# A change to a kernel

A Trainium2 kernel in raw Bass. Each change is traced through the code before it is run; then its result is given, and at the end why.

## The inputs

From the reference program:

~~~python
kernel_name = 'mk_seq_postln_d2_jaxref_r8_9fff14'
~~~

The reference program's inputs, by name, type and shape:

~~~text
L0_attn_q: float32 [2, 1024, 128]
L0_attn_Wq: float32 [128, 128]
L0_attn_Wk: float32 [128, 128]
L0_attn_Wv: float32 [128, 128]
L0_attn_Wo: float32 [128, 128]
L0_attn_gamma: float32 [16]
L0_ffn_gate_w: float32 [64, 128]
L0_ffn_gate_bias: float32 [64]
L0_ffn_Wg: float32 [64, 88, 128]
L0_ffn_Wu: float32 [64, 88, 128]
L0_ffn_Wd: float32 [64, 128, 88]
L0_ffn_Sg: float32 [176, 128]
L0_ffn_Su: float32 [176, 128]
L0_ffn_Sd: float32 [128, 176]
L1_attn_W_q: float32 [128, 128]
L1_attn_W_k: float32 [128, 128]
L1_attn_W_v: float32 [128, 128]
L1_attn_W_o: float32 [128, 128]
L1_attn_W_down_kv: float32 [128, 32]
L1_attn_W_up_k: float32 [32, 128]
L1_attn_W_up_v: float32 [32, 128]
L1_ffn_Wfc_s: float32 [128, 512]
L1_ffn_bfc_s: float32 [512]
L1_ffn_Wproj_s: float32 [512, 128]
L1_ffn_bproj_s: float32 [128]
L1_ffn_Wr: float32 [128, 8]
L1_ffn_Wfc: float32 [8, 128, 512]
L1_ffn_bfc: float32 [8, 512]
L1_ffn_Wproj: float32 [8, 512, 128]
L1_ffn_bproj: float32 [8, 128]
~~~

## The kernel

This version passes the check below. Parts that the changes do not touch are left out, as marked.

~~~python
from contextlib import ExitStack
import numpy as np
import concourse.bass as bass
from concourse import mybir
F32 = mybir.dt.float32
F32R = mybir.dt.float32r
BF16 = mybir.dt.bfloat16
ALU = mybir.AluOpType
ACT = mybir.ActivationFunctionType
AX = mybir.AxisListType
B, S, E = 2, 1024, 128
TOK = B * S
# ... lines 13 to 20 left out
NG = TOK // GW
# ... lines 22 to 28 left out
ROUTED_SCALE = 2.5
CH0 = NE0 * I0 // P
SHI = 2 * I0
CHS = -(-SHI // P)
DL = 32
DECAY = 0.01
NE1, HID = 8, 512
CH1 = HID // P
class Sems:
    def __init__(self, nc, ctx):
        self.nc, self.ctx = nc, ctx
    def __call__(self, name):
        return self.ctx.enter_context(self.nc.semaphore(name))
def wait(eng, sem, value):
    if not isinstance(value, int) or value > 0:
        eng.wait_ge(sem, value)
def sbuf(nc, ctx):
    return lambda name, shape, dt: ctx.enter_context(nc.sbuf_tensor(name, shape, dt))
def psum(nc, ctx):
    return lambda name, width=GW: ctx.enter_context(nc.psum_tensor(name, [P, width], F32))
class SharedL0:
    LOADS = (3 + 3 + 2) * 16
    STORES = 2 * (NPART + NPART + 2 + 2) * 16
    def __init__(self, nc, ctx, QS, KS, QN, KN):
        sb, sem = sbuf(nc, ctx), Sems(nc, ctx)
        self.QS, self.KS, self.QN, self.KN = QS, KS, QN, KN
        self.QP = [sb(f"a0_QP{s}", [PAIRS + 6, HQ, S], BF16) for s in range(2)]
        self.KP = [sb(f"a0_KP{s}", [PAIRS + 6, HQ, S], BF16) for s in range(2)]
        self.part = sb("p0_part", [P, 2, NPART, TOK], BF16)
        self.npart = sb("p0_npart", [2 * 32, NPART, TOK], BF16)
        self.WV, self.gam = sb("a0_WV", [P, P], F32), sb("a0_gam", [P, H], F32)
        self.stored = [sem(f"p0_stored{b}") for b in range(B)]
        self.pack_loaded = [sem(f"pack_loaded{s}") for s in range(2)]
        self.ones_loaded, self.ahead_loaded = sem("ones_loaded"), sem("ahead_loaded")
    def load_ahead(self, sp, wv, gamma, ones):
        sp.dma_start(self.WV[:], wv).then_inc(self.ahead_loaded, 16)
        sp.dma_start(self.gam[:], gamma.partition_broadcast(P)).then_inc(self.ahead_loaded, 16)
        for s in range(2):
            for rows in (self.QP[s][PAIRS + 3:PAIRS + 6], self.KP[s][PAIRS:PAIRS + 3]):
                sp.dma_start(rows.rearrange("p j t -> p (j t)"), ones[0, 0:HQ * S].partition_broadcast(3)).then_inc(self.ones_loaded, 16)
    def store_part(self, sp, g, m, i):
        at = slice(g * GW, (g + 1) * GW)
        dst, copies = ((self.QS, NPART), (self.KS, NPART + 2))[m]
        for copy in range(i, copies, NPART):
            sp.dma_start(dst[:, copy, :, at], self.part[:, m, i, at]).then_inc(self.stored[g // 2], 16)
    def store_norms(self, sp, g):
        at = slice(g * GW, (g + 1) * GW)
        sp.dma_start(self.QN[:, :, at], self.npart[0:H, :, at]).then_inc(self.stored[g // 2], 16)
        sp.dma_start(self.KN[:, :, at], self.npart[32:32 + H, :, at]).then_inc(self.stored[g // 2], 16)
# ... lines 78 to 82 left out
            rows = slice(r, PAIRS, NPART)
            sp.dma_start(self.QP[s][rows], self.QS[heads, :, :, tok].rearrange("h i d t -> (i d) h t")).then_inc(got, 16)
            sp.dma_start(self.KP[s][rows], self.KS[heads, r:r + 3, :, tok].rearrange("h i d t -> (i d) h t")).then_inc(got, 16)
        sp.dma_start(self.QP[s][PAIRS:PAIRS + 3], self.QN[heads, :, tok].rearrange("h i t -> i h t")).then_inc(got, 16)
        sp.dma_start(self.KP[s][PAIRS + 3:PAIRS + 6], self.KN[heads, :, tok].rearrange("h i t -> i h t")).then_inc(got, 16)
def project_l0(nc, X, shared, a, consts):
    ROWS = 32
    with ExitStack() as ctx:
        sb, pb, sem = sbuf(nc, ctx), psum(nc, ctx), Sems(nc, ctx)
        Wq, Wk = sb("p0_Wq", [P, P], F32), sb("p0_Wk", [P, P], F32)
        Hs = sb("p0_Hs", [P, ROWS], F32)
        square = sb("p0_square", [P, 2, TOK], F32)
        k2 = sb("p0_k2", [P, TOK], F32)
        rest = sb("p0_rest", [P, 2, TOK], F32)
        part, npart = shared.part, shared.npart
        nrest = sb("p0_nrest", [2 * ROWS, TOK], F32)
        psQ, psK, psN = ([pb(f"p0_{n}{s}") for s in range(2)] for n in ("psQ", "psK", "psN"))
        (loaded, proj_ready, squared, k2_done, norm_ready, part1, rest_done, part2, part3, norm_step, norm3, consts_loaded) = (
            sem(f"p0_{n}") for n in ("loaded", "proj_ready", "squared", "k2_done", "norm_ready", "part1", "rest_done",
                                     "part2", "part3", "norm_step", "norm3", "consts_loaded"))
        rest_loaded = sem("x_rest_loaded")
        def grp(g):
            return slice(g * GW, (g + 1) * GW)
        with nc.Block() as block:
            @block.sync
            def _(sp):
                sp.dma_start(Wq[:], a["wq0"]).then_inc(loaded, 16)
                sp.dma_start(X[:, grp(0)], a["xT"][:, grp(0)]).then_inc(loaded, 16)
                sp.dma_start(Wk[:], a["wk0"]).then_inc(loaded, 16)
                sp.dma_start(Hs[:], a["head_sum"]).then_inc(loaded, 16)
                sp.dma_start(X[:, GW:], a["xT"][:, GW:]).then_inc(rest_loaded, 16)
                for n, tile in consts.items():
                    sp.dma_start(tile[:], a[n]).then_inc(consts_loaded, 16)
                shared.load_ahead(sp, a["wv0"], a["gamma"], a["ones16"])
                for g in range(2):
                    for m in range(2):
                        for i, written in enumerate((part1, part2, part3)):
                            sp.wait_ge(written, g * 2 + m + 1)
                            shared.store_part(sp, g, m, i)
                    sp.wait_ge(norm_step, g * 3 + 3)
                    sp.wait_ge(norm3, g + 1)
                    shared.store_norms(sp, g)
                sp.wait_ge(consts_loaded, len(consts) * 16)
                sp.wait_ge(shared.stored[0], shared.STORES)
                shared.load(sp, 0)
            @block.tensor
            def _(pe):
                pe.wait_ge(loaded, 64)
                def project(g):
                    if g == 1:
                        pe.wait_ge(rest_loaded, 16)
                    if g >= 2:
                        pe.wait_ge(squared, (g - 1) * 2)
                        pe.wait_ge(part1, (g - 1) * 2)
                        pe.wait_ge(rest_done, (g - 1) * 2)
                    nc.tensor.matmul(psQ[g % 2][:], Wq[:], X[:, grp(g)], start=True, stop=True).then_inc(proj_ready, 1)
                    nc.tensor.matmul(psK[g % 2][:], Wk[:], X[:, grp(g)], start=True, stop=True).then_inc(proj_ready, 1)
                project(0)
                for g in range(NG):
                    if g + 1 < NG:
                        project(g + 1)
                    if g >= 2:
                        pe.wait_ge(norm_step, (g - 2) * 3 + 2)
                    for m in range(2):
                        pe.wait_ge(squared, g * 2 + m + 1)
                        nc.tensor.matmul(psN[g % 2][m * ROWS:(m + 1) * ROWS, :], Hs[:], square[:, m, grp(g)],
                                         start=True, stop=True).then_inc(norm_ready, 1)
            @block.scalar
            def _(act):
                for g in range(NG):
                    for m, ps in enumerate((psQ, psK)):
                        act.wait_ge(proj_ready, g * 2 + m + 1)
                        nc.scalar.activation(part[:, m, 0, grp(g)], ps[g % 2][:], ACT.Copy, scale=(1.0, -2.0)[m]).then_inc(part1, 1)
                        nc.scalar.activation(square[:, m, grp(g)], ps[g % 2][:], ACT.Square).then_inc(squared, 1)
                    for m in range(2):
                        act.wait_ge(rest_done, g * 2 + m + 1)
                        nc.scalar.activation(part[:, m, 1, grp(g)], rest[:, m, grp(g)], ACT.Copy).then_inc(part2, 1)
            @block.vector
            def _(dve):
                for g in range(NG):
                    dve.wait_ge(squared, g * 2 + 1)
                    nc.vector.tensor_tensor(rest[:, 0, grp(g)], psQ[g % 2][:], part[:, 0, 0, grp(g)], ALU.subtract).then_inc(rest_done, 1)
                    dve.wait_ge(squared, g * 2 + 2)
                    nc.vector.tensor_scalar(k2[:, grp(g)], psK[g % 2][:], -2.0, None, ALU.mult).then_inc(k2_done, 1)
                    dve.wait_ge(k2_done, g + 1)
                    nc.vector.tensor_tensor(rest[:, 1, grp(g)], k2[:, grp(g)], part[:, 1, 0, grp(g)], ALU.subtract).then_inc(rest_done, 1)
                    dve.wait_ge(norm_ready, g * 2 + 2)
                    norm = psN[g % 2][0:2 * ROWS, :]
                    nc.vector.tensor_copy(npart[:, 0, grp(g)], norm).then_inc(norm_step, 1)
                    dve.wait_ge(norm_step, g * 3 + 1)
                    nc.vector.tensor_tensor(nrest[:, grp(g)], norm, npart[:, 0, grp(g)], ALU.subtract).then_inc(norm_step, 1)
                    dve.wait_ge(norm_step, g * 3 + 2)
                    nc.vector.tensor_copy(npart[:, 1, grp(g)], nrest[:, grp(g)]).then_inc(norm_step, 1)
            @block.gpsimd
            def _(pool):
                for g in range(NG):
                    for m in range(2):
                        pool.wait_ge(part2, g * 2 + m + 1)
                        nc.gpsimd.tensor_tensor(part[:, m, 2, grp(g)], rest[:, m, grp(g)], part[:, m, 1, grp(g)],
# ... lines 182 to 187 stand in the diff
def pieces(a, b, cut=GW):
    while a < b:
        e = min(b, (a // cut + 1) * cut)
        yield a, e
        a = e
def attention_l0(nc, X, shared, OC, kept, load_ahead, consts, C, output, centred):
# ... lines 194 to 196 left out
    QP, KP, WV = shared.QP, shared.KP, shared.WV
    pack_loaded = shared.pack_loaded
    with ExitStack() as ctx:
        sb, pb, sem = sbuf(nc, ctx), psum(nc, ctx), Sems(nc, ctx)
        V = sb("a0_V", [P, B * KB, P], F32)
        PR = [sb(f"a0_PR{T}", [P, HQ, S], F32) for T in range(NT)]
        OALL = sb("a0_OALL", [P, 2, S], F32)
        ng, lo, hi = (sb(f"a0_{n}", [P, H], F32) for n in ("ng", "lo", "hi"))
        ring = C + [pb("a0_ring2", S)]
        OUT = pb("a0_OUT", S)
        gamma_ready, out_clear, ring_filled, ring_read, clamped, masked, pv_done, out_read = (
            sem(n) for n in ("gamma_ready", "out_clear", "ring_filled", "ring_read", "clamped", "masked", "pv_done", "out_read"))
        def step(it, T, j):
            return VALUES + it * STEPS + T * HQ + j
        with nc.Block() as block:
            @block.sync
            def _(sp):
                def keep(it):
                    b, q = it // NQUAD, it % NQUAD
                    sp.wait_ge(out_read, it + 1)
                    for j in range(HQ):
                        rows = slice((q * HQ + j) * HD, (q * HQ + j + 1) * HD)
                        sp.dma_start(OC[rows, b * S:(b + 1) * S], OALL[j * HP:j * HP + HD, it % 2, :]).then_inc(kept[it % 2], 16)
                shared.load(sp, 1)
                for g in range(2, NG):
                    for m in range(2):
                        for i in range(NPART):
                            shared.store_part(sp, g, m, i)
                    shared.store_norms(sp, g)
                load_ahead(sp)
                for it in range(2, NIT):
                    sp.wait_ge(ring_read, step(it - 1, 0, 0))
                    if it == NQUAD:
                        sp.wait_ge(shared.stored[1], shared.STORES)
                    shared.load(sp, it)
# ... lines 232 to 245 left out
            def _(pe):
# ... lines 247 to 259 left out
                def scores(it, T, j):
                    n, s = step(it, T, j), it % 2
                    if T == 0 and j == 0:
                        pe.wait_ge(pack_loaded[s], (it // 2 + 1) * shared.LOADS)
# ... lines 264 to 289 left out
                pe.wait_ge(shared.ahead_loaded, 32)
# ... lines 291 to 294 left out
                pe.wait_ge(shared.ones_loaded, 64)
# ... lines 296 to 299 left out
                for it in range(NIT):
                    for T in range(NT):
                        for j in range(HQ):
# ... lines 303 to 307 left out
                            if it == NIT - 1 and T == NT - 1 and j == 0:
                                pe.wait_ge(ring_read, step(NIT, 0, 0))
# ... lines 310 to 313 left out
                for n in range(2):
                    pe.wait_ge(kept[n], (NIT // 2 - n) * HQ * 16)
# ... lines 316 to 327 left out
            def _(act):
                for b in range(B):
                    act.wait_ge(ring_filled, b + 1)
                    nc.scalar.activation(V[:, b * KB:(b + 1) * KB].rearrange("p n c -> p (n c)"), ring[b][:], ACT.Copy).then_inc(ring_read, 1)
                for b in range(B):
                    act.wait_ge(ring_filled, B + b + 1)
                    nc.scalar.activation(X[:, b * S:(b + 1) * S], ring[(B + b) % RING][:], ACT.Copy).then_inc(ring_read, 1)
# ... lines 335 to 346 left out
            def _(dve):
                nc.vector.memset(OUT[:], 0.0).then_inc(out_clear, 1)
                dve.wait_ge(shared.ahead_loaded, 32)
                nc.vector.tensor_scalar(ng[:], shared.gam[:], -1.0 / float(np.sqrt(HD)), None, ALU.mult).then_inc(gamma_ready, 1)
                nc.vector.tensor_scalar(lo[:], shared.gam[:], 0.0, None, ALU.is_lt).then_inc(gamma_ready, 1)
                dve.wait_ge(gamma_ready, 2)
                nc.vector.tensor_scalar(hi[:], lo[:], 3.0e38, 1.0, ALU.mult, ALU.add).then_inc(gamma_ready, 1)
# ... lines 354 to 374 left out
class Norm:
    def __init__(self, nc, consts, signals, turn, X, Q, CS, dev_of, inv_of, C, S):
        self.nc, self.consts, self.X, self.base = nc, consts, X, turn * NG
        self.Q, self.CS, self.dev_of, self.inv_of, self.C, self.S = Q, CS, dev_of, inv_of, C, S
        self.centred, self.squared, self.variances, self.kept, self.dev, self.inv, self.spread, self.done = (
            signals[n] for n in ("centred", "squared", "variance", "kept", "dev", "inv", "spread", "done"))
# ... lines 381 to 388 left out
    def keep(self, dve, g):
        dve.wait_ge(self.squared, self.base + g + 1)
        self.nc.vector.tensor_copy(self.CS[g][:], self.C[g][:]).then_inc(self.kept, 1)
    def keep_with_input(self, dve, g):
        dve.wait_ge(self.centred, self.base + g + 1)
        self.nc.vector.tensor_tensor(self.CS[g][:], self.C[g][:], self.of_x(g), ALU.add).then_inc(self.kept, 1)
    def square_kept(self, act, g):
        act.wait_ge(self.kept, self.base + g + 1)
        self.nc.scalar.activation(self.Q[g][:], self.CS[g][:], ACT.Square).then_inc(self.squared, 1)
    def variance(self, pe, g):
        pe.wait_ge(self.squared, self.base + g + 1)
# ... lines 400 to 406 left out
    def invert(self, dve, g):
        dve.wait_ge(self.dev, self.base + g + 1)
        self.nc.vector.reciprocal(self.inv_of[:, g], self.dev_of[:, g]).then_inc(self.inv, 1)
# ... lines 410 to 415 left out
    def rescale(self, dve, g):
        dve.wait_ge(self.spread, self.base + g + 1)
        dve.wait_ge(self.kept, self.base + g + 1)
        self.nc.vector.tensor_tensor(self.of_x(g), self.CS[g][:], self.S[g][:], ALU.mult).then_inc(self.done, 1)
# ... lines 420 to 423 left out
def normalise(nc, name, X, consts, signals, turn, C, update=None, load_ahead=None, ahead=None):
    with ExitStack() as ctx:
        sb, pb = sbuf(nc, ctx), psum(nc, ctx)
        Q, CS = ([sb(f"{name}_{n}{g}", [P, GW], F32) for g in range(NG)] for n in ("Q", "CS"))
# ... lines 428 to 484 left out
class OutputProduct:
    def __init__(self, nc, ctx, name, consts, OC, turned_weights, centred_weights):
        sem = Sems(nc, ctx)
        self.nc, self.consts, self.OC, self.blocks = nc, consts, OC, 2
        self.turned_weights, self.centred_weights = turned_weights, centred_weights
        self.loaded, self.weights_centred, self.weights_kept = (sem(f"wo{name}_{n}") for n in ("loaded", "centred", "kept"))
    loads = 1
    def load(self, sp, src):
        sp.dma_start(self.turned_weights[:, 0:self.blocks], src).then_inc(self.loaded, 16)
    def centre_weights(self, pe, bank):
        pe.wait_ge(self.loaded, self.loads * 16)
# ... lines 496 to 498 left out
    def keep_weights(self, act, bank):
        act.wait_ge(self.weights_centred, 1)
        self.nc.scalar.activation(self.centred_weights[:, 0:self.blocks].rearrange("p n c -> p (n c)"), bank[:, 0:self.blocks * P], ACT.Copy)\
# ... lines 502 to 507 left out
class OutputProductL1(OutputProduct):
    def __init__(self, nc, ctx, consts, OC, turned_weights, centred_weights, last, spread):
        super().__init__(nc, ctx, "1", consts, OC, turned_weights, centred_weights)
        self.last, self.spread = last, spread
    loads = 2
    def load(self, sp, src, spread):
        super().load(sp, src)
        sp.dma_start(self.spread[:], spread).then_inc(self.loaded, 16)
# ... lines 516 to 519 left out
NT_TOK = TOK // P
NSLOT, NRAW = 8, 4
TG0 = NT_TOK // NG
class AheadMoeL0:
    FIRST = 3
    def __init__(self, nc, ctx, X, a):
        sb, sem = sbuf(nc, ctx), Sems(nc, ctx)
        self.nc, self.X, self.a = nc, X, a
        self.W, self.bias = sb("r0_W", [P, NE0], F32), sb("r0_bias", [P, NE0], F32)
        self.tri = sb("r0_tri", [P, NGRP + 1, NGRP], F32)
        self.scores = sb("r0_scores", [P, NT_TOK, NE0], F32)
        self.XH, self.XL = sb("e0_XH", [P, TOK], F32R), sb("e0_XL", [P, TOK], F32R)
        self.RAW = [sb(f"e0_RAW{s}", [P, 3, P], F32) for s in range(NRAW)]
# ... lines 533 to 540 stand in the diff
        sp.dma_start(self.bias[:], self.a["gate_bias"].partition_broadcast(P)).then_inc(self.loaded, 16)
        sp.dma_start(self.tri[:], self.a["earlier"].partition_broadcast(P)).then_inc(self.loaded, 16)
        for c in range(1, NRAW):
            self.load_chunk(sp, c)
    def load_chunk(self, sp, c):
        if c >= NRAW:
            self.await_low(sp, c - NRAW)
        if NRAW <= c < NRAW + CHS:
            sp.wait_ge(self.down_done, (c - NRAW + 1) * NG)
        sp.dma_start(self.RAW[c % NRAW][:], self.a["w_chunks"][c]).then_inc(self.w_loaded[c % NRAW], 16)
# ... lines 551 to 565 stand in the diff
            eng.wait_ge(self.w_low_pool, c + 1)
        else:
            eng.wait_ge(self.w_low_dve, c - NSLOT + 1)
    def logits_of(self, pe, g, norm, bank):
        if g == 0:
            pe.wait_ge(self.loaded, 48)
# ... lines 572 to 576 left out
        last.then_inc(self.logits, 1)
    def scores_of(self, act, g, bank):
        act.wait_ge(self.logits, g + 1)
        self.nc.scalar.activation(self.scores[:, g * TG0:(g + 1) * TG0].rearrange("p t e -> p (t e)"), bank[:, 0:TG0 * NE0],
                                  ACT.Sigmoid).then_inc(self.scored, 1)
    def high_of_x(self, act, g, norm):
        at = slice(g * GW, (g + 1) * GW)
        norm.await_done(act, g)
        self.nc.scalar.activation(self.XH[:, at], self.X[:, at], ACT.Copy).then_inc(self.x_high, 1)
    def low_of_x(self, pool, g):
        at = slice(g * GW, (g + 1) * GW)
        pool.wait_ge(self.x_high, g + 1)
        self.nc.gpsimd.tensor_tensor(self.XL[:, at], self.X[:, at], self.XH[:, at].bitcast(F32), ALU.subtract).then_inc(self.x_split, 1)
# ... lines 590 to 596 stand in the diff
    NSH = CHS * NG
    NCH = CHS + CH0
    N = NCH * NG
    CATCH_UP = 8
    FIRST_WEIGHED = NSH + BEHIND
# ... lines 602 to 604 left out
        return min(N, n - BEHIND + 1 + min(BEHIND - 2, (n - FIRST_WEIGHED) // CATCH_UP))
    def weighed(n):
        return range(weighed_by(n - 1), weighed_by(n))
    def segments(c):
        r0 = (c - CHS) * P
# ... lines 610 to 616 stand in the diff
        return sum(on_pool(m) for m in range(NSH, n + 1))
    XH, XL, RAW, WH, WL, sc = ahead.XH, ahead.XL, ahead.RAW, ahead.WH, ahead.WL, ahead.scores
    with ExitStack() as ctx:
        sb, pb, sem = sbuf(nc, ctx), psum(nc, ctx), Sems(nc, ctx)
        ROUTE = [sb(f"e0_ROUTE{s}", [P, TOK], F32) for s in range(NR)]
# ... lines 622 to 626 left out
        RT = sb("r0_RT", [NE0, TOK], F32)
        top = sb("r0_top", [P, NT_TOK, 8], F32)
        den = sb("r0_den", [P, NT_TOK], F32)
        best, low_best, second, ranks, below = (sb(f"r0_{n}", [P, NT_TOK, NGRP], F32) for n in ("best", "low", "second", "ranks", "below"))
        ch, t1 = (Y[:, n * NT_TOK * NE0:(n + 1) * NT_TOK * NE0].rearrange("p (t e) -> p t e", e=NE0) for n in range(2))
        t2 = last_outputs[:].rearrange("p h c -> p (h c)").rearrange("p (t e) -> p t e", e=NE0)
# ... lines 633 to 639 stand in the diff
        norm = Norm(nc, consts, signals, 1, X, T[16:20], T[20:24], dev_of, inv_of, banks, acc)
# ... lines 641 to 647 stand in the diff
            @block.sync
            def _(sp):
                def load_route(c):
                    if c >= CHS + NR:
                        sp.wait_ge(h_ready, (c - NR - CHS + 1) * NG)
                    for e, p0, p1 in segments(c):
                        sp.dma_start(ROUTE[c % NR][p0:p1], routing[e].partition_broadcast(p1 - p0))\
                            .then_inc(route_loaded[c % NR], 16)
                for c in range(NRAW, NSLOT + NRAW):
# ... lines 657 to 665 stand in the diff
                        ahead.load_chunk(sp, n // NG + 1 + NRAW)
                    for m in weighed(n):
                        if m % NG == NG - 1 and m // NG + NR < NCH:
                            load_route(m // NG + NR)
                load_ahead(sp)
            @block.gpsimd
            def _(pool):
                def low(n):
# ... lines 674 to 684 stand in the diff
            @block.tensor
            def _(pe):
                def product(ps, s, i, g):
                    nc.tensor.matmul(ps[:], WH[s][:, i, :], XH[:, grp(g)], start=True, stop=False)
                    nc.tensor.matmul(ps[:], WH[s][:, i, :], XL[:, grp(g)], start=False, stop=False)
# ... lines 690 to 698 stand in the diff
                def down_shared(n):
                    pe.wait_ge(mul_done, n + 1)
                    nc.tensor.matmul(acc[n % NG][:], RAW[n // NG][:, 2, :], T[n % NTR][:], start=(n < NG), stop=True,
                                     skip_group_check=True).then_inc(down_done, 1)
                def down(n):
                    s, g = n // NG % NSLOT, n % NG
# ... lines 705 to 708 left out
                    for w, h in ((WH, HH), (WL, HH), (WH, HL)):
                        last = nc.tensor.matmul(acc[g][:], w[s][:, 2, :], h[n % NH][:], start=False, stop=True, skip_group_check=True)
                    last.then_inc(down_done, 1)
                for n in range(N):
                    s, g = n // NG % NSLOT, n % NG
                    if n == TURN:
                        turn_weights()
                    if n < NG:
                        pe.wait_ge(ahead.x_split, g + 1)
                    if g == 0:
                        ahead.await_low(pe, n // NG)
                    if n >= 2:
                        pe.wait_ge(silu_done, n - 1)
                    if TURN <= n < TURN + 2:
                        pe.wait_ge(kept, 2 * (n - TURN + 1))
                    product(psG[n % 2], s, 0, g).then_inc(gate_ready, 1)
                    if n >= 2:
                        pe.wait_ge(mul_done, n - 1)
                    product(psU[n % 2], s, 1, g).then_inc(up_ready, 1)
# ... lines 728 to 733 left out
                pe.wait_ge(silu_done, N)
                pe.wait_ge(mul_done, N)
# ... lines 736 to 743 left out
            def _(act):
                def silu(n):
                    act.wait_ge(gate_ready, n + 1)
                    if n >= 2:
                        act.wait_ge(mul_done, n - 1)
                    nc.scalar.activation(SG[n % 2][:], psG[n % 2][:], ACT.Silu).then_inc(silu_done, 1)
                def high(n):
                    act.wait_ge(h_ready, n - NSH + 1)
                    if n - NH >= NSH:
                        act.wait_ge(down_done, n - NH + 1)
                    nc.scalar.activation(HH[n % NH][:], T[n % NTR][:], ACT.Copy).then_inc(high_done, 1)
                for n in range(N + LAG):
                    if n == TURN:
                        for g in range(NG):
                            act.wait_ge(turned, g + 1)
                            nc.scalar.activation(RT[:, grp(g)], banks[g][0:NE0, :], ACT.Copy).then_inc(kept, 1)
                    if n < N:
# ... lines 761 to 766 stand in the diff
                for g in range(NG):
                    norm.deviation(act, g)
            @block.vector
            def _(dve):
                v = nc.vector
                links, products = [0], [0]
                def product(n):
                    dve.wait_ge(up_ready, n + 1)
                    dve.wait_ge(silu_done, n + 1)
                    if NTR <= n < NTR + NSH:
                        dve.wait_ge(down_done, n - NTR + 1)
                    elif n >= NTR and on_pool(n - NTR):
                        dve.wait_ge(low_pool, low_on_pool(n - NTR))
                    nc.vector.tensor_tensor(T[n % NTR][:], SG[n % 2][:], psU[n % 2][:], ALU.mult).then_inc(mul_done, 1)
# ... lines 781 to 787 stand in the diff
                    if on_pool(n):
                        return
                    dve.wait_ge(high_done, n - NSH + 1)
                    nc.vector.tensor_tensor(HL[n % NH][:], T[n % NTR][:], HH[n % NH][:].bitcast(F32), ALU.subtract)\
                        .then_inc(low_dve, 1)
                def link(ins, then=0):
                    links[0] += 1
                    ins.then_inc(step, 1)
                    for _ in range(then):
                        product(products[0])
                        products[0] += 1
                    dve.wait_ge(step, links[0])
# ... lines 800 to 807 left out
                dve.wait_ge(ahead.loaded, 48)
                dve.wait_ge(ahead.scored, NG)
                link(v.tensor_tensor(ch, sc[:], ahead.bias[:].unsqueeze(1).to_broadcast([P, NT_TOK, NE0]), ALU.add))
                v.tensor_tensor(upper, by_group[:, :, 0:4], by_group[:, :, 4:8], ALU.max)
                link(v.tensor_tensor(lower, by_group[:, :, 0:4], by_group[:, :, 4:8], ALU.min), 1)
                v.tensor_tensor(first, upper[:, :, 0:2], upper[:, :, 2:4], ALU.max)
                v.tensor_tensor(other, upper[:, :, 0:2], upper[:, :, 2:4], ALU.min)
                link(v.tensor_tensor(third, lower[:, :, 0:2], lower[:, :, 2:4], ALU.max), 1)
                link(v.tensor_tensor(other, other, third, ALU.max))
                v.tensor_tensor(flat(best).unsqueeze(2), first[:, :, 0:1], first[:, :, 1:2], ALU.max)
                v.tensor_tensor(flat(low_best).unsqueeze(2), first[:, :, 0:1], first[:, :, 1:2], ALU.min)
                link(v.tensor_tensor(flat(second).unsqueeze(2), other[:, :, 0:1], other[:, :, 1:2], ALU.max), 1)
                link(v.tensor_tensor(second[:], second[:], low_best[:], ALU.max))
                link(v.tensor_tensor(best[:], best[:], second[:], ALU.add), 1)
# ... lines 822 to 824 left out
                link(v.tensor_tensor(pair, others, own, ALU.is_ge), 1)
                link(v.tensor_tensor(t1, t1, ahead.tri[:, 0:NGRP].rearrange("p i j -> p (i j)").unsqueeze(1)
                                     .to_broadcast([P, NT_TOK, NE0]), ALU.mult), 1)
                v.tensor_reduce(flat(ranks), t1.rearrange("p t (i j) -> p (t i) j", i=NGRP), AX.X, ALU.add)
                link(v.tensor_reduce(flat(below), t1.rearrange("p t (i j) -> p t j i", i=NGRP), AX.X, ALU.add), 2)
                link(v.tensor_tensor(ranks[:], ranks[:], below[:], ALU.subtract))
                link(v.tensor_tensor(ranks[:], ranks[:], ahead.tri[:, NGRP].unsqueeze(1).to_broadcast([P, NT_TOK, NGRP]), ALU.is_lt), 1)
                link(v.tensor_tensor(t1.rearrange("p t (g e) -> p (t g) e", g=NGRP), by_group, wide(ranks, GSZ), ALU.mult), 1)
                for t in range(NT_TOK):
                    link(v.max(top[:, t], t1[:, t]))
# ... lines 835 to 842 stand in the diff
                for n in range(FIRST_WEIGHED, N + LAG):
                    if n < N:
                        product(n)
                    if n % NG == 2 and NSLOT <= n // NG + 1 < NCH:
                        ahead.split_low(dve, n // NG + 1)
                    if n < N:
                        for m in weighed(n - 1):
                            low(m)
                    for m in weighed(n):
                        weigh(m)
                    if n >= N:
                        for m in weighed(n - 1):
                            low(m)
                for g in range(NG):
                    dve.wait_ge(down_done, N - NG + g + 1)
                    nc.vector.tensor_tensor(Y[:, grp(g)], X[:, grp(g)], acc[g][:], ALU.add).then_inc(y_done, 1)
# ... lines 859 to 865 left out
class SharedL1:
    def __init__(self, nc, ctx):
        sb = sbuf(nc, ctx)
        self.late = sb("p1_late", [P, 4, NPART, S], BF16)
        self.PR = sb("a1_PR", [P, NPR, HQ, GW], F32)
        self.V = sb("a1_V", [P, B * KB, VW], F32)
        self.area = sb("a1_area", [P, 4, GW], F32)
        self.third = self.area[:].rearrange("p w c -> p (w c)").bitcast(BF16).rearrange("p (w c) -> p w c", w=4)
        self.lat = self.PR[0:DL + 1, 2].rearrange("p j c -> p (j c)")
        self.rest = self.PR[:, 0:2].rearrange("p s w c -> p w s c")
def store_third(eng, t, shared, QS, KS):
    for g in range(2):
        for w in range(4):
            at = slice(g * GW, (g + 1) * GW)
            eng.dma_start((QS if w < 2 else KS)[:, w % 2, 2, :, at], shared.third[:, w, at]).then_inc(t["stored"][0], 16)
def project_l1(nc, X, t, mp, shared, QS, KS):
# ... lines 882 to 884 left out
    with ExitStack() as ctx:
        sb, pb, sem = sbuf(nc, ctx), psum(nc, ctx), Sems(nc, ctx)
        W, WV, DEC, ID = t["W"], t["WV"], t["DEC"], t["ID"]
        lat, rest, late, V = shared.lat, shared.rest, shared.late, shared.V
        loaded, dec_loaded, cor_loaded, first_stored = (t[n] for n in ("loaded", "dec_loaded", "cor_loaded", "first_stored"))
# ... lines 890 to 892 left out
        psQ, psKV, psK = ([pb(f"p1_{n}{s}") for s in range(2)] for n in ("psQ", "psKV", "psK"))
        psL, psV = pb("p1_psL"), pb("p1_psV")
        fills = (psV, psKV[0], psKV[1], psL, psV, psKV[0])
        q_ready, kv_ready, kv_read, lat_ready, lat_read, k_ready, v_ready, v_kept, val_done, rest_done, rest_pool, part1, part2, part3, ones_set = (
            sem(f"p1_{n}") for n in ("q_ready", "kv_ready", "kv_read", "lat_ready", "lat_read", "k_ready", "v_ready", "v_kept",
                                     "val_done", "rest_done", "rest_pool", "part1", "part2", "part3", "ones_set"))
        def grp(g):
            return slice(g * GW, (g + 1) * GW)
# ... lines 901 to 905 left out
        with nc.Block() as block:
# ... lines 907 to 919 left out
            def _(pe):
                pe.wait_ge(loaded, 16 * (len(W) + 1))
# ... lines 922 to 968 left out
            def _(act):
                def copy_kv(g):
                    act.wait_ge(kv_ready, g + 1)
                    nc.scalar.activation(kv[:, grp(g)], psKV[g % 2][:], ACT.Copy).then_inc(kv_read, 1)
                def copy_lat(g):
                    act.wait_ge(lat_ready, g + 1)
                    nc.scalar.activation(lat[0:DL, grp(g)], psL[0:DL, :], ACT.Copy).then_inc(lat_read, 1)
                def first_part(g, w):
                    act.wait_ge(val_done, g * NV + w + 1)
                    nc.scalar.activation(part(g, w, 0), val[:, w, g % 2], ACT.Copy).then_inc(part1, 1)
                def second_part(g, w):
                    act.wait_ge(rest_done, g * NV + w + 1)
                    nc.scalar.activation(part(g, w, 1), rest[:, w, g % 2], ACT.Copy).then_inc(part2, 1)
# ... lines 982 to 1047 left out
def ahead_l1_attention(nc, ctx, a):
    sb, sem = sbuf(nc, ctx), Sems(nc, ctx)
    return dict(
        W={n: sb(f"p1_{n}", list(a[n].shape), F32) for n in ("wq", "wk", "wv", "down", "upk")},
        WV=sb("p1_WV", [DL + 1, VW], F32), DEC=sb("p1_DEC", [P, 4, S], F32), COR=sb("a1_COR", [P, 2 * S - P], F32),
        ID=sb("a1_ID", [P, P], BF16),
        loaded=sem("p1_loaded"), dec_loaded=sem("p1_dec_loaded"), cor_loaded=sem("cor_loaded"),
# ... lines 1055 to 1062 left out
class MaxPacks:
    FIRST_LOADS, Q_LOADS, K_LOADS = 5 * 16, 8 * 16, 12 * 16
    def __init__(self, nc, ctx, QS, KS):
        sb, sem = sbuf(nc, ctx), Sems(nc, ctx)
        self.QS, self.KS = QS, KS
        self.Q = [sb(f"a1_QM{s}", [P, 2, 2, S], BF16) for s in range(2)]
        self.K = [sb(f"a1_KM{s}", [P, 2, 2, GW], BF16) for s in range(2)]
        self.q_loaded = [sem(f"qm_loaded{s}") for s in range(2)]
        self.k_loaded = [sem(f"km_loaded{s}") for s in range(2)]
        self.first_loaded = [sem(f"m_first_loaded{g}") for g in range(4)]
# ... lines 1073 to 1098 left out
def attention_l1(nc, t, mp, shared, ones16, QS, KS, OD, RD, OC, X, consts, C, output):
# ... lines 1100 to 1102 left out
    NTILE = HQ * KB // 2
# ... lines 1104 to 1126 left out
    def segments(T, half):
        a, b, cut = half * GW, (half + 1) * GW, T * P
        if cut > a:
            yield a, min(cut, b), T - 1, 0
        if cut < b:
            yield max(cut, a), b, T, 1
# ... lines 1133 to 1136 left out
    with ExitStack() as ctx:
        sb, pb, sem = sbuf(nc, ctx), psum(nc, ctx), Sems(nc, ctx)
        QP = [sb(f"a1_QP{s}", [PAIRS + 2, 2, HQ, 2, GW], BF16) for s in range(2)]
        KP = [sb(f"a1_KP{s}", [PAIRS + 2, HQ, 2, S], BF16) for s in range(2)]
        COR, ID, stored = (t[n] for n in ("COR", "ID", "stored"))
# ... lines 1142 to 1156 left out
        ones_loaded, out_clear, s_filled, s_read, m_filled, m_read, masked, pv_done, out_read, neg_done, m_rows, inverse_done, scaled, mid_done, low_done, sums_spread = (
            sem(n) for n in ("ones_loaded", "out_clear", "s_filled", "s_read", "m_filled", "m_read", "masked", "pv_done", "out_read",
                             "neg_done", "m_rows", "inverse_done", "scaled", "mid_done", "low_done", "sums_spread"))
        def load_pack_q(eng, it, halves=range(2)):
# ... lines 1161 to 1178 left out
        with nc.Block() as block:
# ... lines 1180 to 1257 left out
            def _(pool):
# ... lines 1259 to 1263 left out
                for g in range(NGROUP):
                    T, half = g % NT, g // NT % 2
                    for j in range(HQ):
                        for n, (b, keep) in enumerate(masks(T, half)):
# ... lines 1268 to 1270 left out
                            step = -1 if b < T else 1
# ... lines 1272 to 1416 left out
            def _(dve):
# ... lines 1418 to 1426 left out
                def negate(h):
                    dve.wait_ge(m_read, tile_slot((h + 1) * NTILE - 1) + 1)
                    tops = top[h % 2][:].rearrange("p (j r) -> p j r", j=HQ)
                    high, low = (neg_part[:, i, :].rearrange("p (j a r) -> p j a r", j=HQ, a=2) for i in range(2))
# ... lines 1431 to 1434 left out
                def keep_rows(h):
# ... lines 1436 to 1439 left out
                    turned = mring[k % 2][0:2 * NTILE, :].bitcast(BF16).rearrange("p (a n) -> p a n", a=2)[:, :, 0:P]
# ... lines 1441 to 1485 left out
def ahead_l1(nc, ctx):
    sb, sem = sbuf(nc, ctx), Sems(nc, ctx)
    return dict(
        W=sb("r1_W", [P, NE1], F32), tri=sb("r1_tri", [P, NE1, NE1], F32),
        RAW=[sb(f"e1_RAW{s}", [P, 2, HID], F32) for s in range(2)],
        BF=sb("e1_BF", [P, NX1 * CH1], F32), BP=sb("e1_BP", [P, NX1], F32),
# ... lines 1492 to 1499 left out
def experts_l1(nc, X, Y, t, consts, gates_dram, w_experts, signals, out):
# ... lines 1501 to 1506 left out
    with ExitStack() as ctx:
        sb, pb, sem = sbuf(nc, ctx), psum(nc, ctx), Sems(nc, ctx)
        W, tri, RAW, BF, BP = (t[n] for n in ("W", "tri", "RAW", "BF", "BP"))
        route_loaded, bias_loaded, w_loaded = (t[n] for n in ("route_loaded", "bias_loaded", "w_loaded"))
# ... lines 1511 to 1515 left out
        XH, XL = sb("e1_XH", [P, TOK], F32R), sb("e1_XL", [P, TOK], F32R)
        WH = [sb(f"e1_WH{s}", [P, 2, HID], F32R) for s in range(2)]
        WL = [sb(f"e1_WL{s}", [P, 2, HID], F32R) for s in range(2)]
# ... lines 1519 to 1526 left out
        Q, CS = ([sb(f"n1m_{n}{g}", [P, GW], F32) for g in range(NG)] for n in ("Q", "CS"))
# ... lines 1528 to 1530 left out
        stored = sem("out_stored")
        logits, shifted, exped, step, copied, turned, gates_kept, gates_stored = (
            sem(f"r1_{n}") for n in ("logits", "shifted", "exped", "step", "copied", "turned", "gates_kept", "gates_stored"))
        xh_done, xl_done, w_split = sem("xh_done"), sem("xl_done"), [sem(f"w_split{s}") for s in range(2)]
        gate_loaded = [sem(f"gate_loaded{s}") for s in range(2)]
        hid_ready, gelu_done, high_act, high_dve, low_done, down_done, weighed, y_added = (
            sem(n) for n in ("hid_ready", "gelu_done", "high_act", "high_dve", "low_done", "down_done", "weighed", "y_added"))
        def grp(g):
            return slice(g * GW, (g + 1) * GW)
# ... lines 1540 to 1543 left out
        with nc.Block() as block:
# ... lines 1545 to 1634 left out
            def _(act):
# ... lines 1636 to 1642 left out
                def high(n):
# ... lines 1644 to 1663 left out
            def _(dve):
                links = [0]
                def link(ins):
                    links[0] += 1
                    ins.then_inc(step, 1)
                    dve.wait_ge(step, links[0])
                def low(n):
# ... lines 1671 to 1692 left out
                def add(u):
# ... lines 1694 to 1757 left out
def build(nc, a, out):
# ... lines 1759 to 1769 left out
    with ExitStack() as ctx:
        sb = sbuf(nc, ctx)
        X = sb("X", [P, TOK], F32)
# ... lines 1773 to 1776 left out
        OC = sb("OC", [P, TOK], F32)
        turned_weights, centred_weights = sb("WOT", [P, 2, P], F32), sb("WOC", [P, 2, P], F32)
        last, spread = sb("OC_last", [P, 2, GW], F32), sb("SUMS", [P, P], F32)
        kept = [Sems(nc, ctx)(f"out0_kept{n}") for n in range(2)]
# ... lines 1781 to 1799 left out
        with ExitStack() as moe:
            banks = ExitStack()
            with attention as part:
                packs = MaxPacks(nc, part, q1, k1)
                shared = SharedL1(nc, part)
# ... lines 1805 to 1874 left out
~~~

## The check

Each version is built for the chip and then run in the instruction-level simulator with its race detector on. The run must end, and the outputs must be finite and agree with the reference within bounds. A version can fail by a data race, a semaphore race, a deadlock, NaN or inf, wrong values, a read of memory that it has not written, or a refusal by the build. The simulator fills memory that was never written with NaN and refuses most reads of bytes that still belong to an earlier tile.

## Change 1, to the kernel above

~~~diff
--- before.py
+++ after.py
@@ -182,6 +182,7 @@
                                                 ALU.subtract).then_inc(part3, 1)
                     pool.wait_ge(norm_step, g * 3 + 3)
                     nc.gpsimd.tensor_tensor(npart[:, 2, grp(g)], nrest[:, grp(g)], npart[:, 1, grp(g)], ALU.subtract).then_inc(norm3, 1)
+        nc.clear_and_free_semaphores([loaded, proj_ready, squared, k2_done, norm_ready, part1, rest_done, part2, part3, norm_step, norm3, consts_loaded])
 TILES0 = [[(7, 0, 1024)], [(6, 0, 896), (0, 896, 128)], [(5, 0, 768), (1, 768, 256)],
           [(4, 0, 640), (2, 640, 384)], [(3, 0, 512)]]
 WIDTH0 = [sum(r[2] for r in t) for t in TILES0]
@@ -533,8 +534,8 @@
         self.WH = [sb(f"e0_WH{s}", [P, 3, P], F32R) for s in range(NSLOT)]
         self.WL = [sb(f"e0_WL{s}", [P, 3, P], F32R) for s in range(NSLOT)]
         self.w_loaded = [sem(f"w_loaded{s}") for s in range(NRAW)]
-        self.loaded, self.x_high, self.x_split, self.w_high, self.w_low_pool, self.w_low_dve, self.logits, self.scored, self.down_done = (
-            sem(f"r0_{n}") for n in ("loaded", "x_high", "x_split", "w_high", "w_low_pool", "w_low_dve", "logits", "scored", "down_done"))
+        self.loaded, self.x_high, self.x_split, self.w_high, self.w_rounded, self.w_low_pool, self.w_low_dve, self.logits, self.scored, self.down_done = (
+            sem(f"r0_{n}") for n in ("loaded", "x_high", "x_split", "w_high", "w_rounded", "w_low_pool", "w_low_dve", "logits", "scored", "down_done"))
     def load(self, sp):
         sp.dma_start(self.W[:], self.a["gate_w"]).then_inc(self.loaded, 16)
         self.load_chunk(sp, 0)
@@ -551,15 +552,16 @@
     def split(self, pool, c):
         raw, high, low = self.RAW[c % NRAW], self.WH[c % NSLOT], self.WL[c % NSLOT]
         pool.wait_ge(self.w_loaded[c % NRAW], (c // NRAW + 1) * 16)
-        if c >= NSLOT:
-            pool.wait_ge(self.down_done, (c - NSLOT + 1) * NG)
         self.nc.gpsimd.tensor_copy(high[:], raw[:]).then_inc(self.w_high, 1)
-        if c < NSLOT:
-            pool.wait_ge(self.w_high, c + 1)
-            self.nc.gpsimd.tensor_tensor(low[:], raw[:], high[:].bitcast(F32), ALU.subtract).then_inc(self.w_low_pool, 1)
+        pool.wait_ge(self.w_high, c + 1)
+        self.nc.gpsimd.tensor_tensor(low[:], raw[:], high[:].bitcast(F32), ALU.subtract).then_inc(self.w_low_pool, 1)
+    def split_high(self, act, c):
+        act.wait_ge(self.w_loaded[c % NRAW], (c // NRAW + 1) * 16)
+        act.wait_ge(self.down_done, (c - NSLOT + 1) * NG)
+        self.nc.scalar.activation(self.WH[c % NSLOT][:], self.RAW[c % NRAW][:], ACT.Copy).then_inc(self.w_rounded, 1)
     def split_low(self, dve, c):
         raw, high, low = self.RAW[c % NRAW], self.WH[c % NSLOT], self.WL[c % NSLOT]
-        dve.wait_ge(self.w_high, c + 1)
+        dve.wait_ge(self.w_rounded, c - NSLOT + 1)
         self.nc.vector.tensor_tensor(low[:], raw[:], high[:].bitcast(F32), ALU.subtract).then_inc(self.w_low_dve, 1)
     def await_low(self, eng, c):
         if c < NSLOT:
@@ -590,7 +592,7 @@
 def moe_l0(nc, X, Y, last_outputs, ahead, consts, routing, signals, load_ahead):
     NR = 3
     NH = 4
-    TURN = 20
+    TURN = 23
     BEHIND = 20
     LAG = 3
     NTR = 24
@@ -610,7 +612,7 @@
         for e in range(r0 // I0, (r0 + P - 1) // I0 + 1):
             yield e, max(e * I0, r0) - r0, min((e + 1) * I0, r0 + P) - r0
     def route_count(c):
-        return 16 * sum(len(list(segments(d))) for d in range(CHS, c + 1) if d % NR == c % NR)
+        return 16 * sum(len(list(segments(d))) for d in range(CHS + 1, c + 1) if d % NR == c % NR)
     def on_pool(n):
         return n % NG == 3 and n < N - NG
     def low_on_pool(n):
@@ -633,7 +635,7 @@
         acc = [pb(f"e0_acc{g}") for g in range(NG)]
         psG = [pb(f"e0_psG{s}") for s in range(2)]
         psU = [pb(f"e0_psU{s}") for s in range(2)]
-        banks = (psG[0], psU[0], psG[1], psU[1])
+        banks = (psG[1], psU[1], psG[0], psU[0])
         down_done = ahead.down_done
         dev_of, inv_of = (top[:, 2 * n:2 * n + 2].rearrange("p a (b t) -> p (a b) t", t=GW // P) for n in range(2))
         warm = top[:, 4, 0:1]
@@ -641,7 +643,8 @@
         route_loaded = [sem(f"route_loaded{s}") for s in range(NR)]
         gate_ready, up_ready, silu_done, mul_done, h_ready, high_done, low_dve, low_pool, y_done = (
             sem(n) for n in ("gate_ready", "up_ready", "silu_done", "mul_done", "h_ready", "high_done", "low_dve", "low_pool", "y_done"))
-        step, weights_ready, turned, kept, stored = (sem(f"r0_{n}") for n in ("step", "weights_ready", "turned", "kept", "stored"))
+        step, weights_ready, turned, kept = (sem(f"r0_{n}") for n in ("step", "weights_ready", "turned", "kept"))
+        stored, first_rows = ([sem(f"r0_{n}{g}") for g in range(NG)] for n in ("stored", "first_rows"))
         def grp(g):
             return slice(g * GW, (g + 1) * GW)
         with nc.Block() as block:
@@ -657,9 +660,13 @@
                     ahead.load_chunk(sp, c)
                 for g in range(NG):
                     sp.wait_ge(kept, g + 1)
-                    sp.dma_start(routing[:, grp(g)], RT[:, grp(g)]).then_inc(stored, 16)
-                sp.wait_ge(stored, 16 * NG)
-                for c in range(CHS, CHS + NR):
+                    sp.dma_start(routing[:, grp(g)], RT[:, grp(g)]).then_inc(stored[g], 16)
+                for g in range(NG):
+                    sp.wait_ge(stored[g], 16)
+                    for e, p0, p1 in segments(CHS):
+                        sp.dma_start(ROUTE[CHS % NR][p0:p1, grp(g)], routing[e, grp(g)].partition_broadcast(p1 - p0))\
+                            .then_inc(first_rows[g], 16)
+                for c in range(CHS + 1, CHS + NR):
                     load_route(c)
                 for n in range(FIRST_WEIGHED, N + LAG):
                     if n % NG == 2 and NSLOT + NRAW <= n // NG + 1 + NRAW < NCH:
@@ -674,11 +681,9 @@
                     pool.wait_ge(high_done, n - NSH + 1)
                     nc.gpsimd.tensor_tensor(HL[n % NH][:], T[n % NTR][:], HH[n % NH][:].bitcast(F32), ALU.subtract)\
                         .then_inc(low_pool, 1)
-                for c in range(ahead.FIRST, NSLOT + 1):
+                for c in range(ahead.FIRST, NSLOT):
                     ahead.split(pool, c)
                 for n in range(FIRST_WEIGHED, N + LAG):
-                    if n % NG == 2 and n // NG + 2 < NCH:
-                        ahead.split(pool, n // NG + 2)
                     for m in weighed(n - 1):
                         if on_pool(m):
                             low(m)
@@ -690,9 +695,10 @@
                     return nc.tensor.matmul(ps[:], WL[s][:, i, :], XH[:, grp(g)], start=False, stop=True)
                 def turn_weights():
                     pe.wait_ge(weights_ready, 1)
-                    pe.wait_ge(silu_done, TURN)
-                    pe.wait_ge(mul_done, TURN)
                     for g in range(NG):
+                        if g % 2 == 0:
+                            pe.wait_ge(silu_done, TURN - 1 + g // 2)
+                            pe.wait_ge(mul_done, TURN - 1 + g // 2)
                         for t in range(TG0):
                             last = nc.tensor.transpose(banks[g][0:NE0, t * P:(t + 1) * P], rw[:, g * TG0 + t], consts["ident"][:])
                         last.then_inc(turned, 1)
@@ -761,6 +767,8 @@
                         silu(n)
                     for m in weighed(n - 1):
                         high(m)
+                    if n % NG == 2 and NSLOT <= n // NG + 2 < NCH:
+                        ahead.split_high(act, n // NG + 2)
                 nc.scalar.activation(warm, consts["eps"][:], ACT.Sqrt)
                 for g in range(NG):
                     norm.square(act, g)
@@ -781,7 +789,9 @@
                 def weigh(n):
                     c, g = n // NG, n % NG
                     dve.wait_ge(mul_done, n + 1)
-                    if g == 0:
+                    if c == CHS:
+                        dve.wait_ge(first_rows[g], 16 * len(list(segments(c))))
+                    elif g == 0:
                         dve.wait_ge(route_loaded[c % NR], route_count(c))
                     nc.vector.tensor_tensor(T[n % NTR][:], T[n % NTR][:], ROUTE[c % NR][:, grp(g)], ALU.mult).then_inc(h_ready, 1)
                 def low(n):
@@ -835,8 +845,8 @@
                     link(v.match_replace(t2[:, t], top[:, t], t1[:, t], 1e30), t % 2)
                 link(v.scalar_tensor_tensor(t1, t2, 1e29, sc[:], ALU.is_ge, ALU.mult), 1)
                 link(v.tensor_reduce(den[:], t1, AX.X, ALU.add), 1)
-                link(v.tensor_scalar(den[:], den[:], 1e-20, 1 / ROUTED_SCALE, ALU.add, ALU.mult))
-                link(v.reciprocal(den[:], den[:]))
+                link(v.tensor_scalar(den[:], den[:], 1e-20, 1 / ROUTED_SCALE, ALU.add, ALU.mult), 1)
+                link(v.reciprocal(den[:], den[:]), 1)
                 v.tensor_tensor(rw[:], t1, den[:].unsqueeze(2).to_broadcast([P, NT_TOK, NE0]), ALU.mult).then_inc(weights_ready, 1)
                 for n in range(products[0], BEHIND + NSH):
                     product(n)
~~~

### Trace

1. Hunks in order.
 - `project_l0`: `nc.clear_and_free_semaphores([...])` on 12 semaphores after the Block; `rest_loaded` is not listed.
 - `AheadMoeL0`: new semaphore `w_rounded`. `split` on gpsimd is only for c < 8. New `split_high` on scalar writes `WH[c % 8]`. `split_low` waits on `w_rounded`.
 - `TURN` goes from 20 to 23; `route_count` starts at `CHS + 1`; `banks` becomes (psG1, psU1, psG0, psU0).
 - `stored` and `first_rows` are lists of four. Sync loads the first route chunk by group.
 - Gpsimd loses splits of c ≥ 8. `turn_weights` waits per pair of banks. Scalar gains `split_high` at `n % NG == 2`.
 - `weigh` waits on `first_rows[g]` for `c == CHS`. Two `link` calls gain one product each.

2. The clear. Can an increment of a listed semaphore still be outstanding? The four `loaded` DMAs are awaited by `pe.wait_ge(loaded, 64)`, and `consts_loaded` by sync. The last `part3` and `norm3` increments (g = 3) have no wait inside the Block. The next Block stores g = 2 and 3 with bare `shared.store_part(sp, g, m, i)`, so the kernel already needs the Block end to order engine completions, and the clear sits behind the same end. None of the 12 names is used after the Block: `shared` and `rest_loaded` are separate. Whether a freed number is handed out at once, and how the call combines with the exit of `ctx`, are matters of the builder that no printed line settles. The Trainium skill does not say. This remains a residual risk, with no proven fault.

3. Sizes. `FIRST_WEIGHED = NSH + 20`. The old gpsimd loop split c = 8 in its prologue and then `n // NG + 2` from `FIRST_WEIGHED`. For every chunk exactly once, n = 26 must be outside and n = 30 inside, so NSH = 8, CHS = 2 and FIRST_WEIGHED = 28.

4. Products before `weights_ready`. Could DVE ask for a product that PE issues only after the turn? The printed `then` values are 1, 1, 1, 1 for lower, third, second and best; then 1, 1, 2, 1, 1; then eight from `t % 2` over 16 tiles; then 1, 1. The sum is 20, matching the old TURN, so the cut lines can add none. The two new ones make 22, so products 0..21 come before `weights_ready`. PE stops at n = 23 and has issued 0..22. Closed.

5. PE inside `turn_weights`. For g = 0 it waits for `silu_done` and `mul_done` at 22, which products 0..21 supply. For g = 2 it waits for 23, which is product 22. DVE issues it after `weights_ready` from `range(products[0], BEHIND + NSH)` = 22..27. Its `up_ready` of 23 is from PE n = 22, before the turn. `silu(22)` is in scalar's n = 22, before scalar waits for `turned`. There is no cycle.

6. Banks. Is any bank overwritten while still read? The last user of psG[1] and psU[1] is n = 21, so counts of 22 free banks[0] and banks[1]. The last user of psG[0] and psU[0] is n = 22, so counts of 23 free banks[2] and banks[3]. After the turn n = 23 has parity 1 and waits for `kept` ≥ 2*(23-23+1) = 2, so banks 0 and 1 have been copied. n = 24 has parity 0 and waits for 4. The order swap matches the odd TURN. At the end Norm uses the same four banks after `silu_done` and `mul_done` at N. Closed.

7. Does moving n = 20..22 before the turn need data not yet there? n = 20 needs chunk 5, and its load waits for `down_done` ≥ (5-4+1)*4 = 8. In the old kernel that count was also needed at n = 20, where `await_low` precedes that iteration's product, so `down_shared(7)` is issued by n = 19. The exact lines (728 to 733) are left out. `T` needs no wait before n = 24. Chunk 6 is first needed at n = 24.

8. `split_high`, first trip: n = 26, c = 8. It waits for `w_loaded[0]` ≥ 48. Chunks 4 and 8 are loaded by sync in `range(NRAW, NSLOT + NRAW)` = 4..11, before sync waits for `kept`, and chunk 0 earlier, in `load`. Chunk 11 needs `await_low(7)`, so `w_low_pool` ≥ 8, and the new prologue `range(ahead.FIRST, NSLOT)` ends with chunk 7. `down_done` ≥ 4 is long past. An n below 24 gives c < 8 and is skipped.

9. Middle trip: n = 34, c = 10, waiting for `down_done` ≥ 12, so down(11). Can scalar wait for something PE issues only after a later silu? `weighed_by(31)` = 12, so m = 11 is weighed at n = 31. `high(11)` on scalar and `low(11)` on gpsimd come at n = 32. With LAG = 3, PE's down of m = 11 falls by n = 34. PE's product at 34 needs `silu_done` ≥ 33, and scalar has done `silu(34)` before the split. In general the need is for m = n - 23, weighed at n - 3 or earlier as catch-up grows. PE's down schedule is left out, but its loop would need a lag past three to close a cycle; the printed tails all run to `N + LAG`. The suspicion closes on printed lines only to that extent.

10. DVE: `split_low(8)` at n = 30 waits for `w_rounded` ≥ 1, supplied at scalar n = 26. In general DVE at n takes c = n//4+1, rounded by scalar at n - 4. Last trip: c = NCH - 1 is rounded at n = 4(NCH-3)+2 and lowered four iterations later, still below N. Every c from 8 up is done once on each engine.

11. Memory edges. WH[s] is written after `down_done` (c-7)*4, behind the old chunk's reads in PE, where the skill's tensor page says matmuls complete in program order. WL[s] is written by DVE after `w_rounded`, so it inherits that order. RAW is replaced only after `await_low(c - NRAW)`: `w_low_dve` follows DVE's read, which follows scalar's. PE reads WH after `w_low_dve`, which implies `w_rounded`. The `w_high` counts stay c + 1 for c = 0..7. Output F32R from a scalar Copy of fp32 is the form `high_of_x` uses, with both operands in SBUF; the low part is raw minus the actual high, so rounding details cancel.

12. Routes. Chunk 2 goes to ROUTE[2]. Each group waits for `stored[g]` at 16, the full DMA count, and reads only the columns of `grp(g)` that this store wrote. `first_rows[g]` reaches 16 per segment, exactly what `weigh` asks, for each g. After the loop all four stores have landed, so `load_route(3)` and `load_route(4)` read complete rows. Chunk 5 reuses ROUTE[2] after `h_ready` ≥ 4, and `route_count(5)` counts d = 5 alone, since chunk 2 no longer increments `route_loaded[2]`. Chunks 3 and 4 count themselves. Exact.

13. Could sync hang? It waits for `kept` g+1 up to 4 at the turn, which needs only steps 4 and 5. DVE waits for `first_rows` first at n = 28, after the turn.

14. Weighing. No printed line gives a race, a cycle or a wrong count. The riskiest new access is scalar's write to WH[c % 8], closed by `act.wait_ge(self.down_done, (c - NSLOT + 1) * NG)`. The remaining doubt is the semaphore clear: reuse right after it could be a semaphore race, or a second release could be refused. The forecast is a pass.

Verdict before the run: it passes the check (chance of passing: 70 in 100).

### Result

The version failed with a semaphore race.

~~~text
SemaphoreRace: DVE (I-2219) increments semaphore 123:out_clear from 0 to 1 but is not ordered after Pool (I-284), which cleared it: on hardware the increment may land before that and be discarded.
~~~

## Trying a fix

The message pairs the `out_clear` increment by DVE (I-2219), 0 to 1, with an earlier clear by Pool (I-284). The added `nc.clear_and_free_semaphores([...])` stands after the Block of `project_l0`. The Block end orders the last uses before the clear, but nothing orders the clear before the other engines. `attention_l0` then creates `out_clear`, likely on freed number 123, and DVE opens with `nc.vector.memset(OUT[:], 0.0).then_inc(out_clear, 1)`, with no wait. DVE may run ahead of Pool, and the late clear would discard the increment. Step 14 left this as a doubt. A repair can order every engine after the clear. A wait before the `memset` would order DVE's increments but not every other engine's; an all-engine barrier directly after the clear covers all twelve numbers and keeps them free. No other printed place clears semaphores.

~~~diff
--- before.py
+++ after.py
@@ -184,4 +184,5 @@
                     nc.gpsimd.tensor_tensor(npart[:, 2, grp(g)], nrest[:, grp(g)], npart[:, 1, grp(g)], ALU.subtract).then_inc(norm3, 1)
         nc.clear_and_free_semaphores([loaded, proj_ready, squared, k2_done, norm_ready, part1, rest_done, part2, part3, norm_step, norm3, consts_loaded])
+        nc.all_engine_barrier()
 TILES0 = [[(7, 0, 1024)], [(6, 0, 896), (0, 896, 128)], [(5, 0, 768), (1, 768, 256)],
           [(4, 0, 640), (2, 640, 384)], [(3, 0, 512)]]
~~~

Pool reaches the barrier only after its clear, and DVE leaves it only after Pool has arrived, so every increment on a reused number follows the clear. No count and no on-chip memory changes. The barrier stands between two Blocks, right after the Block end that every engine reaches anyway, and no engine issues a new wait inside a Block, so no cycle arises. The risks are how the builder spells and tracks the barrier, and a later fault that this early report hid; the rest of the trace found none. Chance of passing: 85 in 100.

The patched version passed the check.

The pass confirms that a barrier right after the clear is enough in the simulator, and that no second fault was hidden behind the first; the patched version was not run on a chip. It is a cure: the order that was missing is supplied, and the twelve semaphores are still cleared and freed. It also orders more than the reported race needs: engines such as sync, whose first loads use no freed semaphore, now also wait for Pool. The printed code shows no second place to mend. The order of the calls in `build` is left out, and `attention_l1` creates an `out_clear` too; that the message means the one in `attention_l0` is inferred. The barrier supplies the missing order in either case.

## Why change 1 failed

The rule, as the message applies it, is that an increment must be ordered after a clear of its semaphore, not only the clear after the old uses. Before the change no printed line cleared these semaphores here, and the kernel with its unwaited opening `memset` passed. The Trainium skill's architecture overview says that engines run in parallel and synchronise only through semaphores, so a chip is exposed too: a lost increment could hang a waiter (not run).

The trace in hindsight. Step 2 went wrong. It asked only about the old uses of the twelve semaphores, then left reuse as "matters of the builder that no printed line settles". The call's name says that the numbers are freed, and `attention_l0` requests eight new semaphores. The test was to assume reuse and look at each engine's first instructions in that Block for an increment with no wait before it, with no barrier printed after the clear. Step 14 named a semaphore race as a leftover doubt, yet set it aside for "No printed line gives a race" and chose the write to `WH` as the riskiest access.

Recounting the deciding numbers of steps 3, 4 and 9 changes nothing: `FIRST_WEIGHED` is 28, the `then` values sum to 20 and become 22, and `split_high` at n = 34 needs `down_done` of 12. The patched version leaves those MoE changes as they were and passed.

To carry over. When a change clears and frees semaphores between Blocks, check both sides of the clear: the old uses must be ordered before it, and every increment of a semaphore that can take a freed number must be ordered after it. An increment with no wait before it is the easiest to find, but a wait helps only if it leads back to the clear.
